# A change to a kernel

A Trainium2 kernel in raw Bass. Each change is traced through the code before it is run; then its result is given, and at the end why.

## The inputs

From the reference program:

~~~python
kernel_name = 'mk_xattn_ffn_d2_seqx_r4_52b75c'
~~~

The reference program's inputs, by name, type and shape:

~~~text
x: float32 [4, 1024, 256]
ctx_1024: float32 [4, 77, 256]
mask_Bx1xSxS2_ik0: int32 [4, 1, 1024, 77]
L0_xattn_W_q: float32 [256, 256]
L0_xattn_W_k: float32 [256, 256]
L0_xattn_W_v: float32 [256, 256]
L0_xattn_W_o: float32 [256, 256]
L0_ffn_w_q: float32 [2048, 256]
L0_ffn_keys: float32 [8, 64, 2, 128]
L0_ffn_expert_down: float32 [4096, 256]
L0_ffn_expert_up: float32 [4096, 256]
L0_ffn_norm_w: float32 [256]
L1_xattn_W_q: float32 [256, 256]
L1_xattn_W_k: float32 [256, 256]
L1_xattn_W_v: float32 [256, 256]
L1_xattn_W_o: float32 [256, 256]
L1_ffn_Wr: float32 [256, 8]
L1_ffn_br: float32 [8]
L1_ffn_W1: float32 [8, 256, 256]
L1_ffn_b1: float32 [8, 256]
L1_ffn_W2: float32 [8, 256, 256]
L1_ffn_b2: float32 [8, 256]
~~~

## The kernel

This version passes the check below. Parts that the changes do not touch are left out, as marked.

~~~python
from contextlib import ExitStack
import concourse.bass as bass
from concourse import mybir
F32 = mybir.dt.float32
BF16 = mybir.dt.bfloat16
F16 = mybir.dt.float16
I32 = mybir.dt.int32
U32 = mybir.dt.uint32
ALU = mybir.AluOpType
ACT = mybir.ActivationFunctionType
AX = mybir.AxisListType
P = 128
D = 256
DC = D // P
B, S, SK = 4, 1024, 77
N = B * S
TILES = N // P
TPB = S // P
H, DK = 16, 16
HU = H // 2
GRP = 4
BANK = 512
LN_EPS = 1e-5
RMS_EPS = 1e-6
PH, NKEYS, TOPK = 8, 64, 8
KS = 8.0
E8, CAP = 8, N // 8
def row_scale(nc, ctx, mv, scale, rms, name):
# ... lines 29 to 33 left out
    a_ready = ctx.enter_context(nc.semaphore(name + "_a_ready"))
    root_ready = ctx.enter_context(nc.semaphore(name + "_root_ready"))
    step = ctx.enter_context(nc.semaphore(name + "_step"))
    rounds = 2 if rms else 1
    def on_vector(dve):
        n = 0
        for k in range(rounds):
            if k == 0:
                dve.tensor_scalar(a[:], var, LN_EPS, None, ALU.add).then_inc(a_ready, 1)
            else:
                dve.tensor_tensor(t[:], scale[:], scale[:], ALU.mult).then_inc(step, 1)
                n += 1
                dve.wait_ge(step, n)
                dve.tensor_tensor(t[:], t[:], var, ALU.mult).then_inc(step, 1)
                n += 1
                dve.wait_ge(step, n)
                dve.tensor_scalar(a[:], t[:], RMS_EPS, None, ALU.add).then_inc(a_ready, 1)
            dve.wait_ge(root_ready, k + 1)
            dve.reciprocal(r[:], root[:]).then_inc(step, 1)
            n += 1
            dve.wait_ge(step, n)
            dve.tensor_tensor(t[:], r[:], r[:], ALU.mult).then_inc(step, 1)
            n += 1
            dve.wait_ge(step, n)
            dve.wait_ge(a_ready, k + 1)
            dve.tensor_tensor(t[:], t[:], a[:], ALU.mult).then_inc(step, 1)
            n += 1
            dve.wait_ge(step, n)
            dve.tensor_scalar(t[:], t[:], -0.5, 1.5, ALU.mult, ALU.add).then_inc(step, 1)
            n += 1
            dve.wait_ge(step, n)
            if k == 0:
                dve.tensor_tensor(scale[:], r[:], t[:], ALU.mult).then_inc(step, 1)
            else:
                dve.tensor_tensor(r[:], r[:], t[:], ALU.mult).then_inc(step, 1)
                n += 1
                dve.wait_ge(step, n)
                dve.tensor_tensor(scale[:], scale[:], r[:], ALU.mult).then_inc(step, 1)
            n += 1
            dve.wait_ge(step, n)
    def on_scalar(act):
        for k in range(rounds):
            act.wait_ge(a_ready, k + 1)
# ... lines 77 to 83 stand in the diff
        def sem(name):
            return ctx.enter_context(nc.semaphore(f"{tag}_{name}"))
        QU = H // GRP
# ... lines 87 to 90 left out
        ident = sb("ident", [P, P])
        bm = sb("bm", [P, HU])
        DR = D if route is None else D + E8
        if early is None:
# ... lines 95 to 98 left out
        wq, wo = (sb(n, [P, DC, DR]) for n in ("wq", "wo"))
# ... lines 100 to 104 left out
        scale = sb("scale", [P, TILES])
        xa = sb("xa", [P, 2, D])
        xr = sb("xr", [P, 2, D])
        if keep is None:
# ... lines 109 to 111 left out
        q_hi, q_lo = sb("q_hi", [P, 2, DC, P], F16), sb("q_lo", [P, 2, DC, P], F16)
        pr = sb("pr", [P, 2, 2, UC * P])
        mx = sb("mx", [P, 2, QU, GRP])
        pT = sb("pT", [P, 2, GROUPS[1], P])
        rs = sb("rs", [P, H])
        o = sb("o", [P, D])
# ... lines 118 to 124 stand in the diff
            rk = sb("rk", [P, DC, B, SK])
            rt = sb("rt", [P, 2, H, 2, DK // 2])
            qr = sb("qr", [P, D])
# ... lines 128 to 131 left out
        def ps(name, shape):
            return ctx.enter_context(nc.psum_tensor(f"{tag}_{name}", shape, F32))
        ps_s = ps("ps_s", [P, 2, BANK])
        ps_t = ps("ps_t", [P, 2, GRP, P])
        ps_m = ps("ps_m", [P, 2, DC, P])
        ps_q = ps("ps_q", [P, 2, DC, P])
        ps_v = ps("ps_v", [P, BANK])
        ps_w = ps("ps_w", [P, BANK])
        q_flat = ps_q[:].rearrange("p a c t -> p (a c t)")
        context_loaded, consts = sem("context_loaded"), sem("consts")
        if fresh:
            fresh_sums, fresh_ready = sem("fresh_sums"), sem("fresh_ready")
            all_loaded = [sem(f"all_loaded{g}") for g in range(4)]
        if rope:
            keys_turned, turned, rotated, qT_ready = (sem(n) for n in ("keys_turned", "turned", "rotated", "qT_ready"))
        if mask is not None:
            mask_ready = sem("mask_ready")
        proj_ready, proj_used, setup_done = (sem(n) for n in ("proj_ready", "proj_used", "setup_done"))
        key_fit, key_split, keys_spread, q_low = (sem(n) for n in ("key_fit", "key_split", "keys_spread", "q_low"))
        zeroed, spread, spread_too = sem("zeroed"), sem("spread"), sem("spread_too")
        xa_loaded = [sem(f"xa_loaded{p}") for p in range(2)]
        xr_loaded = [sem(f"xr_loaded{p}") for p in range(2)]
        stored = [sem(f"stored{p}") for p in range(2)]
        y_ready, yo_ready, yo_copied, q_ready, q_copied = (sem(n) for n in (
            "y_ready", "yo_ready", "yo_copied", "q_ready", "q_copied"))
        s_ready, max_ready, p_ready, pT_ready, pT_copied = (sem(n) for n in (
            "s_ready", "max_ready", "p_ready", "pT_ready", "pT_copied"))
        av_ready, sum_inv, o_ready, out_ready, res_done, stats = (sem(n) for n in (
            "av_ready", "sum_inv", "o_ready", "out_ready", "res_done", "stats"))
# ... lines 161 to 167 stand in the diff
            if route:
# ... lines 169 to 180 stand in the diff
            for h in range(HU):
                cut = min(SK, -(h * SK) % P)
                pieces += [(u, h, k, n) for k, n in ((0, cut), (cut, SK - cut)) if n]
        CUT = len(pieces) * 2 // 3
        def spread_values(eng, part, done):
            eng.wait_ge(zeroed, B)
            eng.wait_ge(proj_used, B)
            for u, h, k, n in part:
                c, at = divmod(h * SK + k, P)
                eng.dma_start(vals_bd[at:at + n, :, u * UC + c, h * (DK + 1):(h + 1) * (DK + 1)],
                              vals[k:k + n, :, u * HU + h, :]).then_inc(done, 16)
# ... lines 192 to 197 stand in the diff
            if early is None:
                sp.dma_start(cT[:], ctxT).then_inc(context_loaded, 16)
                sp.dma_start(wv[:], wvT).then_inc(context_loaded, 16)
                sp.dma_start(wk[:], wkT).then_inc(consts, 16)
            for dst, src in ((bm[:], bmask), (ident[:], ident_d), (wq[:, :, 0:D], wqT), (wo[:, :, 0:D], woT)):
                sp.dma_start(dst, src).then_inc(consts, 16)
            if route:
                sp.dma_start(wq[:, :, D:DR], route.wr_d).then_inc(consts, 16)
# ... lines 206 to 209 left out
            if mask is not None:
                sp.dma_start(identb[:], identb_d).then_inc(consts, 16)
# ... lines 212 to 269 left out
        def _(pe):
            if early is None:
                pe.wait_ge(context_loaded, 32)
            else:
                pe.wait_ge(early.loaded, 16 * len(early.tiles))
# ... lines 275 to 292 left out
            if route:
                route.project(pe, wq, pr, ps_w).then_inc(proj_ready, 1)
# ... lines 295 to 298 left out
            def scores(j, p, k):
# ... lines 300 to 307 left out
                bank = ps_s[:, k % 2, 0:GRP * SK]
# ... lines 309 to 338 left out
            def step(i, t, c):
# ... lines 340 to 360 left out
                if inside(i + 2):
                    if not (isinstance(i, int) and i == -2):
                        pe.wait_ge(q_low, i + 2)
                    if rope:
                        for k in range(DC):
                            last = pe.matmul(q_flat[:, 0:DR], yoT[:, 0, k, :], wq[:, k, :],
                                             start=(k == 0), stop=(k == DC - 1))
                    else:
                        for m in range(DC):
                            for k in range(DC):
                                last = pe.matmul(ps_q[:, 0, m, :], wq[:, k, m * P:(m + 1) * P], yoT[:, 0, k, :],
# ... lines 372 to 376 left out
                if inside(i - 1):
                    if not (isinstance(i, int) and i == 1):
                        pe.wait_ge(res_done, i - 1)
                    if route and i in COUNTED:
                        route.tally(pe, COUNTED[i], ps_w)
                    for k in range(DC):
                        last = pe.matmul(ps_w[:, 0:DR], yoT[:, 1, k, :], wo[:, k, :], start=(k == 0), stop=(k == DC - 1))
                    last.then_inc(out_ready, 1)
                weighted_values(i, 2)
                if rope and inside(i + 2):
                    pe.wait_ge(rotated, i + 3)
                    for k in range(DC):
                        last = pe.transpose(turned_q[:, k, :], qr[:, k * P:(k + 1) * P], ident[:])
# ... lines 390 to 395 stand in the diff
                pe.wait_ge(keys_spread, HU)
            steps(pe, step)
            if route:
                pe.wait_ge(res_done, TILES)
                route.tally(pe, LAST_BATCH, ps_w).then_inc(route.counted, 1)
        @block.scalar
        def _(act):
            for g in range(4 if fresh else 0):
                at = slice(g * TILES // 4, (g + 1) * TILES // 4)
                act.dma_start(x_all[:, at, :], x_in[at].rearrange("t p d -> p t d")).then_inc(all_loaded[g], 16)
            if not fresh:
                scale_act(act)
            def spread_keys():
                act.wait_ge(key_split, DC)
                for h in range(HU):
                    act.activation(keys_bd[:, 0, 0, :, h, :], k_hi[:, 0], ACT.Copy, scale=bm[:, h:h + 1]).then_inc(keys_spread, 1)
# ... lines 412 to 415 left out
            def copy_weights(i, k):
                if inside(i):
                    act.wait_ge(pT_ready, i * QU + k + 1)
                    n = GROUPS[k % 2 + 1] - GROUPS[k % 2]
                    act.activation(pT[:, k % 2, 0:n], ps_t[:, k % 2, 0:n], ACT.Copy).then_inc(pT_copied, 1)
            def exps(j, p, e):
                if inside(j):
                    for k in range(2 * e, 2 * e + 2):
                        act.wait_ge(max_ready, j * QU + k + 1)
                        for h in range(GRP):
                            at = ((k % 2) * GRP + h) * SK
                            last = act.activation(pr[:, p, e, at:at + SK], ps_s[:, k % 2, h * SK:(h + 1) * SK], ACT.Exp,
                                                  scale=-1.0, bias=mx[:, p, k, h:h + 1])
                        last.then_inc(p_ready, 1)
            def step(i, t, c):
                if isinstance(i, int) and i == -3:
                    return
                copy_weights(i, 0)
                copy_weights(i, 1)
                act.wait_ge(yo_ready, i + 3)
                a, b = (0 if inside(i + 2) else 1), (2 if inside(i - 1) else 1)
                act.activation(yoT[:, a:b], ps_m[:, a:b], ACT.Copy).then_inc(yo_copied, 1)
                exps(i + 1, (c + 1) % 2, 0)
                copy_weights(i, 2)
                if not rope and inside(i + 2):
                    act.wait_ge(q_ready, i + 3)
                    act.activation(q_hi[:, c % 2], ps_q[:, 0], ACT.Copy, scale=k_unit[:, 0:1]).then_inc(q_copied, 1)
                copy_weights(i, 3)
                if rope and inside(i + 2):
                    act.wait_ge(qT_ready, i + 3)
                    if isinstance(i, int) and i == -2:
# ... lines 447 to 452 stand in the diff
                act.wait_ge(early.loaded, 16 * len(early.tiles))
                for b in range(B):
                    act.activation(vals_bd[:, b], wk[:, 0, 0:VW].unsqueeze(1).broadcast_to([P, 2 * UC, VW]), ACT.Copy,
                                   scale=0.0).then_inc(zeroed, 1)
# ... lines 457 to 463 left out
        def _(dve):
            def statistics(first, last):
                n = TILES // 4
                for g in range(first, last):
                    dve.wait_ge(all_loaded[g], 16)
                    for i in range(g * n, (g + 1) * n):
                        dve.bn_stats(st_all[:, i, :], x_all[:, i, :]).then_inc(fresh_sums, 1)
                    for i in range(g * n, (g + 1) * n):
                        dve.wait_ge(fresh_sums, i + 1)
                        dve.bn_aggr(mv[:, i, :], st_all[:, i, :]).then_inc(fresh_ready, 1)
            def normalise(j, half, p):
# ... lines 475 to 477 left out
                dve.tensor_scalar(y[:, p, :], xa[:, p, :], mv[:, bass.ds(j, 1), 0], scale[:, bass.ds(j, 1)],
                                  ALU.subtract, ALU.mult).then_inc(y_ready, 1)
# ... lines 480 to 483 left out
            def less_max(j, p, k):
# ... lines 485 to 488 left out
                dve.tensor_reduce(mx[:, p, k], s, AX.X, ALU.min).then_inc(max_ready, 1)
            def rotate(j, p):
# ... lines 491 to 496 left out
                at = bass.ds(j % TPB, 1)
# ... lines 498 to 508 left out
            def low(j, p):
# ... lines 510 to 512 left out
                dve.scalar_tensor_tensor(q_lo[:, p], turned_q if rope else ps_q[:, 0], k_unit[:, 0:1], q_hi[:, p],
                                         ALU.mult, ALU.subtract).then_inc(q_low, 1)
# ... lines 515 to 531 left out
            for c in range(DC):
# ... lines 533 to 555 left out
                dve.tensor_reduce(k_max[:, c:c + 1], k32[c], AX.X, ALU.max, apply_absolute_value=True).then_inc(key_fit, 1)
            dve.wait_ge(key_fit, DC)
            dve.tensor_reduce(k_max[:, DC:DC + 1], k_max[:, 0:DC], AX.X, ALU.max).then_inc(key_fit, 1)
# ... lines 559 to 561 left out
            dve.reciprocal(k_fit[:], k_unit[:]).then_inc(key_fit, 1)
# ... lines 563 to 568 left out
            for c in range(DC):
                dve.scalar_tensor_tensor(k_lo[:, c].rearrange("p b k -> p (b k)"), k32[c], k_fit[:, 0:1],
                                         k_hi[:, c].rearrange("p b k -> p (b k)"), ALU.mult, ALU.subtract).then_inc(key_split, 1)
# ... lines 572 to 580 left out
            if route:
                dve.wait_ge(proj_ready, n + 1)
                dve.tensor_copy(wo[:, :, D:DR], ps_w[:, 0:DC * E8].rearrange("p (c e) -> p c e", c=DC))
                dve.tensor_copy(route.total[:], ps_w[:, DC * E8:(DC + 1) * E8]).then_inc(proj_used, 1)
# ... lines 585 to 592 left out
            def step(i, t, c):
# ... lines 594 to 600 left out
                if inside(i - 1):
# ... lines 602 to 604 left out
                    dve.wait_ge(out_ready, i)
# ... lines 606 to 609 left out
                    dve.tensor_tensor(sums(i - 1, q), ps_w[:, 0:D].unsqueeze(1), xr[:, q:q + 1, :], ALU.add).then_inc(res_done, 1)
# ... lines 611 to 614 left out
                if inside(i):
                    dve.wait_ge(av_ready, i + 1)
                    ov = ps_v[:, 0:H * (DK + 1)].rearrange("p (h e) -> p h e", h=H)
                    dve.reciprocal(rs[:].unsqueeze(2), ov[:, :, DK:DK + 1]).then_inc(sum_inv, 1)
# ... lines 619 to 625 left out
                if inside(i - 1):
                    dve.wait_ge(stats, i * 3 - 2)
                    dve.nop(nofuse=True)
                    dve.bn_aggr(ag[:], st[:]).then_inc(stats, 1)
# ... lines 630 to 635 stand in the diff
                if route and i in CHOSEN:
                    route.logits(dve, CHOSEN[i], mv)
                    route.choose(dve, CHOSEN[i])
# ... lines 639 to 643 left out
            if route:
                dve.wait_ge(stats, TILES * 3)
                route.rates(dve, LAST_BATCH, mv)
                route.logits(dve, LAST_BATCH, mv)
                route.choose(dve, LAST_BATCH)
                dve.wait_ge(route.counted, 1)
                route.take_counts(dve, LAST_BATCH, ps_w)
                route.rank(dve, LAST_BATCH)
                route.place(dve, LAST_BATCH)
KH = PH * TOPK
NF = 32
PARTS = 2
SEL = 2 + PARTS
PAIRS = TILES // 2
WS = 2.0 ** 15
# ... lines 659 to 664 stand in the diff
        self.hid = ctx.enter_context(nc.sbuf_tensor("pb_hid", [P, 2, NF, 2 * P], F32))
        self.nw = ctx.enter_context(nc.sbuf_tensor("pb_nw", [P, DC], F32))
# ... lines 667 to 674 stand in the diff
                (self.raw, a["down"].rearrange("p c f r -> p c (f r)"), self.down_loaded)]
def product_key_experts(nc, x_in, x_out, mv, pk, up_d, ident_d, identh_d, iota8_d, iota_d, also=()):
    with ExitStack() as ctx:
        def sb(name, shape, dt=F32):
            return ctx.enter_context(nc.sbuf_tensor("pe_" + name, shape, dt))
        def sem(name):
            return ctx.enter_context(nc.semaphore("pe_" + name))
        def ps(name, shape, dt=F32):
            return ctx.enter_context(nc.psum_tensor("pe_" + name, shape, dt))
        NS = 2 * PH
        T2 = 2 * P
        NB = P // TB
# ... lines 687 to 703 stand in the diff
        iota8 = sb("iota8", [P, TOPK, TOPK], BF16)
        sim = sb("sim", [P, 2, NS, NKEYS])
        HS = 2 * PH
        top, topi = sb("top", [P, 2 * NS, TOPK]), sb("topi", [P, 2 * NS, TOPK], U32)
# ... lines 708 to 717 left out
        sel = sb("sel", [P, SEL, 2, KH], F16)
        selT = sb("selT", [P, SEL, P, 2], F16)
        iota = sb("iota", [P, P // 2, 2], F16)
        rows = sb("rows", [P, 2, TG, P], F16)
        eq = sb("eq", [P, TG, NF], F16)
        cols = sb("cols", [P, 2, PARTS, TG, NF], F16)
        xr, xo = sb("xr", [P, 2, D]), sb("xo", [P, 2, D])
        st, ag = sb("st", [P, 2, 6]), sb("ag", [P, 2, 2])
        ps_h, ps_w, ps_o = ps("ps_h", [P, 2, 2, T2]), ps("ps_w", [P, 2, NF, TG]), ps("ps_o", [P, 2, D])
# ... lines 727 to 736 stand in the diff
        chain, sel_ready, selT_ready, selT_copied = (sem(n) for n in ("chain", "sel_ready", "selT_ready", "selT_copied"))
        h_ready, hid_ready, one_hot, eq_ready, w_ready, weighted = (sem(n) for n in (
            "h_ready", "hid_ready", "one_hot", "eq_ready", "w_ready", "weighted"))
        out_ready, summed, stats = sem("out_ready"), sem("summed"), sem("stats")
        scale_dve, scale_act = row_scale(nc, ctx, mv, scale, True, "pe_ln")
        STEPS = 13
        block = ctx.enter_context(nc.Block())
# ... lines 744 to 746 left out
        def _(sp):
            sp.dma_start(x[:], pair_of(x_in, 0)).then_inc(x_loaded, 16)
            for dst, src in ((ident, ident_d), (identh, identh_d), (iota8, iota8_d), (iota, iota_d)):
# ... lines 750 to 762 left out
            for m in range(PAIRS - 3):
# ... lines 764 to 766 left out
                for dst, src, done in also[m::PAIRS - 3]:
                    sp.dma_start(dst, src).then_inc(done, 16)
            for m in range(PAIRS - 3, PAIRS):
                store(m)
                if m < PAIRS - 1:
                    residual(m + 1)
# ... lines 773 to 786 stand in the diff
                if not (isinstance(m, int) and m < 2):
                    pe.wait_ge(selT_copied, m - 1)
                elif m == 1:
                    pe.wait_ge(xT_ready, 1)
                for q in range(2):
                    for c in range(DC):
                        last = pe.transpose(ps_t[:, c, q * P:(q + 1) * P], y[:, q, c * P:(c + 1) * P], ident[:])
# ... lines 794 to 804 stand in the diff
                                     start=(k == 0 and n == 0), stop=(k == DC - 1 and n == 2))
                if quarter == 3:
                    last.then_inc(s_ready, 1)
            def hidden(m, p, g):
                if g == 0:
                    pe.wait_ge(x_split, m + 1)
                n = m * HG + g
                if not (isinstance(n, int) and n < 2):
                    pe.wait_ge(hid_ready, n - 1)
                for j in range(2):
                    f = 2 * g + j
                    for c in range(DC):
                        for n, (w_part, x_part) in enumerate(((down_hi, x_hi), (down_hi, x_lo), (down_lo, x_hi))):
# ... lines 818 to 831 left out
            def outputs(m, p, between=None):
# ... lines 833 to 841 left out
                last.then_inc(out_ready, 1)
            def selections(m):
                pe.wait_ge(sel_ready, m + 1)
                pe.wait_ge(xT_ready, m + 2 if not (isinstance(m, int) and m == PAIRS - 1) else PAIRS)
# ... lines 846 to 848 left out
            def step(m, p, turns=True):
                for k in range(NG):
                    weights(m, k)
                    for g in range(k * HG // NG, (k + 1) * HG // NG):
                        hidden(m + 1, 1 - p, g)
                    similarities(m + 1, 1 - p, k * 2 // NG, k % 4)
                if turns:
# ... lines 856 to 873 stand in the diff
            pe.wait_ge(up_loaded, 16)
            step(0, 0)
            step(1, 1)
            with pe.Fori(1, PAIRS // 2 - 1) as mm:
# ... lines 878 to 880 left out
            for k in range(NG):
                weights(PAIRS - 1, k)
# ... lines 883 to 893 stand in the diff
                act.wait_ge(yT_ready, m + 1)
                act.activation(x_hi[:, p], ps_t[:], ACT.Copy, scale=YS)
                act.activation(xT[:, p], ps_t[:], ACT.Copy).then_inc(xT_ready, 1)
            def similarities(m, q):
                i = m * 2 + q
                act.wait_ge(s_ready, i + 1)
                if not (isinstance(m, int) and m == 0):
                    act.wait_ge(chain, (m - 1) * STEPS + 3)
                act.activation(sim[:, q].rearrange("p s k -> p (s k)"), ps_s[:].rearrange("p g n -> p (g n)"),
                               ACT.Copy, scale=back[:, 1:2]).then_inc(sim_ready, 1)
            def gelu(m, p, g):
                if g == 0 and not (isinstance(m, int) and m < 2):
                    act.wait_ge(out_ready, m - 1)
                act.wait_ge(h_ready, m * HG + g + 1)
                act.activation(hid[:, p, 2 * g:2 * g + 2, :], ps_h[:, g % 2], ACT.Gelu,
                               scale=back[:, 0:1]).then_inc(hid_ready, 1)
            def selections(m):
                act.wait_ge(selT_ready, m + 1)
                if not (isinstance(m, int) and m == 0):
                    act.wait_ge(one_hot, m * NG)
                act.activation(selT[:], ps_sel.unsqueeze(3).broadcast_to([P, SEL, P, 2]), ACT.Copy).then_inc(selT_copied, 1)
            def step(m, p, turns=True):
                for g in range(HG):
                    gelu(m + 1, 1 - p, g)
                    if g == HG // 2 - 1:
                        similarities(m + 1, 0)
                similarities(m + 1, 1)
                if turns:
# ... lines 922 to 932 stand in the diff
            for g in range(HG):
                gelu(0, 0, g)
# ... lines 935 to 937 left out
            with act.Fori(1, PAIRS // 2 - 1) as mm:
                for p in range(2):
                    step(mm * 2 + p, p)
# ... lines 941 to 956 stand in the diff
                dve.wait_ge(x_loaded, m * 16 + 16)
                if not (isinstance(m, int) and m == 0):
                    dve.wait_ge(yT_ready, m)
                for q in range(2):
                    i = m * 2 + q
                    last = dve.tensor_scalar(y[:, q, :], x[:, q, :], mv[:, bass.ds(i, 1), 0], scale[:, bass.ds(i, 1)],
                                             ALU.subtract, ALU.mult)
                last.then_inc(y_ready, 1)
            def winners(m, p):
# ... lines 966 to 971 left out
                for q in range(2):
                    dve.wait_ge(sim_ready, m * 2 + q + 1)
# ... lines 974 to 1020 left out
                dve.scalar_tensor_tensor(kind(1), far[:], -float(NF), ij[:, 1], ALU.mult, ALU.add).then_inc(sel_ready, 1)
                assert n[0] == STEPS, n[0]
            def expand(m, k):
# ... lines 1024 to 1031 left out
                at = slice(k * TG, (k + 1) * TG)
                narrow, wide = [P, TG, NF // 2, 2], [P, TG, P // 2, 2]
                halves = eq[:].rearrange("p t (a b) -> p t a b", b=2)
                dve.tensor_tensor(halves, selT[:, 1, at].unsqueeze(2).broadcast_to(narrow),
                                  iota[:, 0:NF // 2].unsqueeze(1).broadcast_to(narrow), ALU.is_equal).then_inc(eq_ready, 1)
# ... lines 1037 to 1044 left out
            def weigh(m, p, k):
# ... lines 1046 to 1048 left out
                for q in range(2):
                    v = hid[:, p, :, q * P + k * TG:q * P + (k + 1) * TG]
                    dve.tensor_tensor(v, v, ps_w[:, q], ALU.mult).then_inc(weighted, 1)
            def finish(m, p):
                dve.wait_ge(out_ready, m + 1)
# ... lines 1054 to 1069 left out
            def step(m, p, before=True, turns=True, follows=True):
                if turns:
                    norm(m + 2)
                expand(m, 0)
                for k in range(NG):
                    if k < NG - 1:
                        expand(m, k + 1)
                    weigh(m, p, k)
                    if k == 6 and before:
                        finish(m - 1, 1 - p)
                if follows:
                    winners(m + 1, 1 - p)
                if turns:
                    split(m + 2, p)
            def split(m, p):
                dve.wait_ge(xT_ready, m + 1)
# ... lines 1086 to 1110 stand in the diff
            step(1, 1)
            with dve.Fori(1, PAIRS // 2 - 1) as mm:
                for p in range(2):
# ... lines 1114 to 1120 left out
BATCHES = ((0, 14), (14, 24), (24, 28), (28, 32))
# ... lines 1122 to 1128 left out
class Routed:
    def __init__(self, nc, ctx, filled, slots_d, wr_d, wo_d):
        def sb(name, shape):
            return ctx.enter_context(nc.sbuf_tensor("rd_" + name, shape, F32))
# ... lines 1133 to 1136 left out
        self.ident, self.upper, self.ones = sb("ident", [P, P]), sb("upper", [P, P]), sb("ones", [P, P])
# ... lines 1138 to 1140 left out
        self.loaded, self.small_loaded = (ctx.enter_context(nc.semaphore("rd_" + n)) for n in ("loaded", "small_loaded"))
        self.spread, self.mean2, self.scale, self.va, self.half, self.t, self.dm = (sb(n, [P, TILES]) for n in (
            "spread", "mean2", "scale", "va", "half", "t", "dm"))
        self.total = sb("total", [P, E8])
        self.part, self.raw, self.lg, self.d, self.ex, self.eq, self.oh = (sb(n, [P, TILES, E8]) for n in (
            "part", "raw", "lg", "d", "ex", "eq", "oh"))
# ... lines 1147 to 1150 left out
        self.mx, self.se, self.gate, self.first, self.ranks, self.keep, self.slot = (sb(n, [P, TILES]) for n in (
            "mx", "se", "gate", "first", "rank", "keep", "slot"))
        self.put = ctx.enter_context(nc.sbuf_tensor("rd_put", [P, TILES], U32))
        self.ones_ready, self.chain, self.d_ready, self.ex_ready, self.oh_ready, self.counted, self.put_ready, self.scattered = (
            ctx.enter_context(nc.semaphore("rd_" + n)) for n in (
# ... lines 1156 to 1159 left out
        self.taken_loaded = [ctx.enter_context(nc.semaphore(f"rd_taken_loaded{e}")) for e in range(EARLY)]
# ... lines 1161 to 1169 left out
    def batch(self, b, t):
        lo, hi = BATCHES[b]
# ... lines 1172 to 1191 left out
    def rates(self, dve, b, mv):
        at = slice(*BATCHES[b])
        scale, va, half, t = self.scale[:, at], self.va[:, at], self.half[:, at], self.t[:, at]
# ... lines 1195 to 1202 left out
    def logits(self, dve, b, mv):
        lo, hi = BATCHES[b]
        at, wide = slice(lo, hi), [P, hi - lo, E8]
# ... lines 1206 to 1215 left out
    def choose(self, dve, b):
        lo, hi = BATCHES[b]
        at, wide = slice(lo, hi), [P, hi - lo, E8]
# ... lines 1219 to 1221 left out
        dve.tensor_tensor(d, self.lg[:, at], mx.unsqueeze(2).broadcast_to(wide), ALU.subtract).then_inc(self.d_ready, 1)
# ... lines 1223 to 1225 left out
        dve.tensor_tensor(self.oh[:, at], first.unsqueeze(2).broadcast_to(wide), iota_b, ALU.is_equal).then_inc(self.oh_ready, 1)
    def exps(self, act, b):
        at = slice(*BATCHES[b])
        act.wait_ge(self.d_ready, b + 1)
        act.activation(self.ex[:, at], self.d[:, at], ACT.Exp).then_inc(self.ex_ready, 1)
    def tally(self, pe, b, ps):
        lo, hi = BATCHES[b]
# ... lines 1233 to 1242 left out
    def rank(self, dve, b):
        lo, hi = BATCHES[b]
        at, n = slice(lo, hi), hi - lo
# ... lines 1246 to 1259 left out
    def place(self, dve, b):
        at = slice(*BATCHES[b])
        pos, rank, keep, slot = self.batch(b, self.pos), self.ranks[:, at], self.keep[:, at], self.slot[:, at]
# ... lines 1263 to 1281 left out
    def loads(self, a):
        names = ("br", "ident", "upper", "iota_e", "number", "b1", "b2")
        here = (self.br, self.ident, self.upper, self.iota, self.number, self.b1, self.b2)
        loads = [(t[:], a[n], self.small_loaded) for n, t in zip(names, here)]
        for e in range(E8):
            loads += [(t[:, e], a[n][:, e], self.loaded) for n, t in (("w1", self.w1), ("w2", self.w2))]
        self.needed, self.count = len(names), len(loads) - len(names)
        return loads
def routed_experts(nc, out, mv, slots_d, rd):
    with ExitStack() as ctx:
        def sb(name, shape, dt=F32):
            return ctx.enter_context(nc.sbuf_tensor("re_" + name, shape, dt))
        def sem(name):
            return ctx.enter_context(nc.semaphore("re_" + name))
        def ps(name, shape, dt=F32):
            return ctx.enter_context(nc.psum_tensor("re_" + name, shape, dt))
        ST = CAP // P
        ident, scattered = rd.ident, rd.scattered
        b1, b2, w1, w2 = rd.b1, rd.b2, rd.w1, rd.w2
        taken = rd.taken + [sb(f"taken{e}", [P, ST, ROW]) for e in range(EARLY, E8)]
        back = sb("back", [P, E8, ST], U32)
# ... lines 1303 to 1305 left out
        taken_loaded = rd.taken_loaded + [sem(f"taken_loaded{e}") for e in range(EARLY, E8)]
        in_ready, t_ready, t_copied, h_ready, h_copied, e_ready, biased, e_done = (sem(n) for n in (
            "in_ready", "t_ready", "t_copied", "h_ready", "h_copied", "e_ready", "biased", "e_done"))
        returned = [sem(f"returned{p}") for p in range(2)]
# ... lines 1310 to 1362 left out
        def _(act):
            act.wait_ge(rd.small_loaded, 16 * rd.needed)
            def turned(e):
                act.wait_ge(t_ready, e + 1)
                act.activation(eT[:, e % 2], ps_t[:], ACT.Copy).then_inc(t_copied, 1)
# ... lines 1368 to 1411 left out
class Early:
    def __init__(self, nc, ctx):
        shapes = (("cT", [P, DC, B * SK]), ("wv", [P, DC, D]), ("wk", [P, DC, D]), ("wkr", [P, DC, D]))
        self.tiles = [ctx.enter_context(nc.sbuf_tensor("ea_" + n, s, F32)) for n, s in shapes]
        self.loaded = ctx.enter_context(nc.semaphore("ea_loaded"))
    def loads(self, *sources):
        return [(t[:], src, self.loaded) for t, src in zip(self.tiles, sources)]
def program(nc, x, ctxT, mask, a0, a1, pk, me, c, out):
    def rows(name):
        return nc.dram_tensor(name, [TILES, P, D], F32).ap()
    x1, x2 = rows("x1"), rows("x2")
    slots_d = nc.dram_tensor("slots_d", [E8 * CAP, ROW], F32).ap()
    with ExitStack() as ctx:
        filled = ctx.enter_context(nc.semaphore("rd_filled"))
        mv = ctx.enter_context(nc.sbuf_tensor("mv", [P, TILES, 2], F32))
# ... lines 1427 to 1433 stand in the diff
                                + early.loads(ctxT, a1[2], a1[1], a1[4]))
        rd = Routed(nc, ctx, filled, slots_d, me["wr"], me["a1_on"])
        attention(nc, "a1", x2, out, mv[:], ctxT, *a1[:4], c["bmask"], c["ident"],
                  rope=(c["cos_k"], c["sin_k"], c["cos_q"], c["sin_q"]), mask=mask, identb_d=c["identb"], keep=rd.rows,
                  late=rd.loads(me), route=rd, early=early)
        routed_experts(nc, out, mv[:], slots_d, rd)
# ... lines 1440 to 1506 left out
~~~

## The check

Each version is built for the chip and then run in the instruction-level simulator with its race detector on. The run must end, and the outputs must be finite and agree with the reference within bounds. A version can fail by a data race, a semaphore race, a deadlock, NaN or inf, wrong values, a read of memory that it has not written, or a refusal by the build. The simulator fills memory that was never written with NaN and refuses most reads of bytes that still belong to an earlier tile.

## Change 1, to the kernel above

~~~diff
--- before.py
+++ after.py
@@ -77,7 +77,7 @@
             act.activation(root[:], a[:], ACT.Sqrt).then_inc(root_ready, 1)
     return on_vector, on_scalar
 def attention(nc, tag, x_in, x_out, mv, ctxT, wqT, wkT, wvT, woT, bmask, ident_d, rope=None, mask=None,
-              identb_d=None, keep=None, also=(), late=(), fresh=False, route=None, early=None):
+              identb_d=None, keep=None, also=(), late=(), fresh=False, route=None, early=None, prep=None):
     with ExitStack() as ctx:
         def sb(name, shape, dt=F32):
             return ctx.enter_context(nc.sbuf_tensor(f"{tag}_{name}", shape, dt))
@@ -118,7 +118,7 @@
         st = sb("st", [P, 6])
         ag = sb("ag", [P, 2])
         if fresh:
-            x_all, st_all = sb("x_all", [P, TILES, D]), sb("st_all", [P, TILES, 6])
+            x_all, st_all = prep.x_all, sb("st_all", [P, TILES, 6])
         if rope:
             cos_k, sin_k = sb("cos_k", [P, SK]), sb("sin_k", [P, SK])
             cos, sin = sb("cos", [P, TPB, DK // 2]), sb("sin", [P, TPB, 2, DK // 2])
@@ -161,7 +161,6 @@
         scale_dve, scale_act = row_scale(nc, ctx, mv, scale, False, tag + "_ln")
         NCONST = 4 + (4 if rope else 1) + (1 if mask is not None else 0) + (2 if route else 0)
         NXA = 16 * (2 if mask is not None else 1)
-        FIRST, LAST = 2, TILES - 5
         def inside(k):
             return not isinstance(k, int) or 0 <= k < TILES
         def steps(eng, step):
@@ -169,12 +168,7 @@
                 for i in range(-1, TILES + 1):
                     step(i, 0, i)
                 return
-            for i in range(-3, FIRST):
-                step(i, 0, i)
-            with eng.Fori(FIRST // 2, (LAST + 1) // 2) as t:
-                for c in range(2):
-                    step(t * 2 + c, t, c)
-            for i in range(LAST + 1, TILES + 1):
+            for i in range(-3, TILES + 1):
                 step(i, 0, i)
         pieces = []
         for u in range(2):
@@ -192,6 +186,7 @@
         def sums(i, p):
             return xo[:, p:p + 1, :] if keep is None else keep[:, bass.ds(i, 1), 0:D]
         turned_q = ps_q[:, 1] if route is None else ps_m[:, 0]
+        spare = ps_q[:, 1].rearrange("p c t -> p (c t)")
         block = ctx.enter_context(nc.Block())
         @block.sync
         def _(sp):
@@ -390,6 +385,8 @@
                     last.then_inc(qT_ready, 1)
                 scores(i + 1, (c + 1) % 2, 3)
                 weighted_values(i, 3)
+                if prep:
+                    prep.products(pe, i, spare, ident)
             if route:
                 step(-2, 0, -2)
                 pe.wait_ge(setup_done, 1)
@@ -447,6 +444,8 @@
                         act.wait_ge(key_fit, DC + 3)
                     act.activation(q_hi[:, c % 2], turned_q, ACT.Copy, scale=k_unit[:, 0:1]).then_inc(q_copied, 1)
                 exps(i + 1, (c + 1) % 2, 1)
+                if prep:
+                    prep.copies(act, i, spare)
                 if route and i - 1 in CHOSEN:
                     route.exps(act, CHOSEN[i - 1])
             if early is not None:
@@ -630,6 +629,8 @@
                     dve.wait_ge(stats, i * 3 - 1)
                     dve.nop(nofuse=True)
                     dve.tensor_copy(mv[:, bass.ds(i - 1, 1), :], ag[:].unsqueeze(1)).then_inc(stats, 1)
+                if prep:
+                    prep.on_vector(dve, i, spare)
                 if route and i in RATED:
                     dve.wait_ge(stats, i * 3)
                     route.rates(dve, RATED[i], mv)
@@ -659,6 +660,10 @@
 YS, DS = 2.0 ** 11, 2.0 ** 14
 TG = 16
 TB = 8
+PIECES = 4
+PIECE = NF * P // PIECES
+FOUND = DC * PIECES + 7
+FOLD_AT, MOST_AT, SPLIT_AT = 4, 15, 19
 class ProductKeys:
     def __init__(self, nc, ctx):
         NS = 2 * PH
@@ -667,8 +672,103 @@
         self.wq = self.hid[:, 0, 0:NS, :]
         self.kT = self.hid[:, 0, NS:NS + NS * NKEYS // (2 * P), :].rearrange("p a (b k) -> p (a b) k", k=NKEYS)
         self.raw = self.hid[:, 1].rearrange("p f t -> p (f t)").rearrange("p (c n) -> p c n", c=DC)
+        self.fold = self.hid[:, 0, NS + NS // 4:NS + NS // 4 + NS * NKEYS * DC // (2 * P), :].rearrange("p a b -> p (a b)")
         self.keys_loaded = ctx.enter_context(nc.semaphore("pb_keys_loaded"))
         self.down_loaded = ctx.enter_context(nc.semaphore("pb_down_loaded"))
+        def sb(name, shape, dt=F32):
+            return ctx.enter_context(nc.sbuf_tensor("pb_" + name, shape, dt))
+        self.halves = sb("halves", [P, 2, DC, NF, P], F16)
+        self.x_all = self.halves[:].rearrange("p h c f r -> p (h c f r)").bitcast(F32).rearrange("p (t d) -> p t d", t=TILES)
+        self.fold_hi, self.fold_lo = sb("fold_hi", [P, DC * NS * NKEYS], F16), sb("fold_lo", [P, DC * NS * NKEYS], F16)
+        self.parts, self.fold_parts, self.peak, self.peaks = (sb(n, [P, k]) for n, k in (
+            ("parts", DC * PIECES), ("fold_parts", 2), ("peak", DC), ("peaks", 2)))
+        self.most, self.one_row = sb("most", [1, 2]), sb("one_row", [1, P])
+        self.unit, self.fit, self.back, self.to_fit = (sb(n, [P, 2]) for n in ("unit", "fit", "back", "to_fit"))
+        self.fold_ready, self.fold_copied, self.found, self.most_ready, self.fit_ready, self.hi_ready, self.lo_ready = (
+            ctx.enter_context(nc.semaphore("pb_" + n)) for n in (
+                "fold_ready", "fold_copied", "found", "most_ready", "fit_ready", "hi_ready", "lo_ready"))
+    def products(self, pe, i, bank, ident):
+        r = i - FOLD_AT
+        if 0 <= r < 2 * PIECES:
+            if r == 0:
+                pe.wait_ge(self.keys_loaded, 48)
+            else:
+                pe.wait_ge(self.fold_copied, r)
+            c, g = divmod(r, PIECES)
+            for s in range(4):
+                last = pe.matmul(bank[:, s * NKEYS:(s + 1) * NKEYS], self.wq[:, 4 * g + s, c * P:(c + 1) * P],
+                                 self.kT[:, 4 * g + s, :], start=True, stop=True)
+            last.then_inc(self.fold_ready, 1)
+        if i == MOST_AT:
+            pe.wait_ge(self.found, FOUND)
+            for k in range(2):
+                last = pe.transpose(bank[0:1, k * P:(k + 1) * P], self.peaks[:, k:k + 1], ident[:])
+            last.then_inc(self.most_ready, 1)
+        if i == MOST_AT + 2:
+            pe.wait_ge(self.found, FOUND + 1)
+            pe.matmul(bank[:, 0:2], self.one_row[:], self.most[:], start=True, stop=True).then_inc(self.most_ready, 1)
+    def copies(self, act, i, bank):
+        r = i - FOLD_AT
+        if 0 <= r < 2 * PIECES:
+            act.wait_ge(self.fold_ready, r + 1)
+            act.activation(self.fold[:, r * 4 * NKEYS:(r + 1) * 4 * NKEYS], bank, ACT.Copy,
+                           scale=self.nw[:, r // PIECES:r // PIECES + 1]).then_inc(self.fold_copied, 1)
+        n = i - SPLIT_AT
+        if 0 <= n < 2 + DC * PIECES:
+            if n == 0:
+                act.wait_ge(self.fit_ready, 1)
+            hi, lo, full, scale = self.piece(n)
+            act.activation(hi, full, ACT.Copy, scale=scale).then_inc(self.hi_ready, 1)
+    def piece(self, n):
+        at = slice((n % 2) * PIECE, (n % 2 + 1) * PIECE)
+        if n < 2:
+            return self.fold_hi[:, at], self.fold_lo[:, at], self.fold[:, at], self.fit[:, 1:2]
+        c, j = divmod(n - 2, PIECES)
+        at = slice(j * PIECE, (j + 1) * PIECE)
+        hi, lo = (self.halves[:, h, c].rearrange("p f r -> p (f r)")[:, at] for h in range(2))
+        return hi, lo, self.raw[:, c, at], self.to_fit[:, c:c + 1]
+    def on_vector(self, dve, i, bank):
+        r = i - FOLD_AT
+        if r == 0:
+            dve.memset(self.one_row[:], 1.0).then_inc(self.found, 1)
+            dve.wait_ge(self.down_loaded, 16)
+        if 0 <= r < DC * PIECES:
+            c, j = divmod(r, PIECES)
+            dve.tensor_reduce(self.parts[:, r:r + 1], self.raw[:, c, j * PIECE:(j + 1) * PIECE], AX.X, ALU.max,
+                              apply_absolute_value=True).then_inc(self.found, 1)
+        k = r - DC * PIECES
+        if 0 <= k < 2:
+            dve.wait_ge(self.fold_copied, 2 * PIECES)
+            dve.tensor_reduce(self.fold_parts[:, k:k + 1], self.fold[:, k * PIECE:(k + 1) * PIECE], AX.X, ALU.max,
+                              apply_absolute_value=True).then_inc(self.found, 1)
+        if k == 2:
+            dve.wait_ge(self.found, DC * PIECES + 3)
+            dve.tensor_reduce(self.peak[:], self.parts[:].rearrange("p (c j) -> p c j", c=DC), AX.X, ALU.max).then_inc(self.found, 1)
+            dve.tensor_reduce(self.peaks[:, 1:2], self.fold_parts[:], AX.X, ALU.max).then_inc(self.found, 1)
+            dve.wait_ge(self.found, DC * PIECES + 5)
+            dve.tensor_tensor(self.peak[:], self.peak[:], self.nw[:], ALU.mult).then_inc(self.found, 1)
+            dve.wait_ge(self.found, DC * PIECES + 6)
+            dve.tensor_reduce(self.peaks[:, 0:1], self.peak[:], AX.X, ALU.max, apply_absolute_value=True).then_inc(self.found, 1)
+        if i == MOST_AT + 1:
+            dve.wait_ge(self.most_ready, 1)
+            dve.tensor_reduce(self.most[:], bank[0:1, 0:2 * P].rearrange("p (k n) -> p k n", k=2), AX.X, ALU.max).then_inc(self.found, 1)
+        if i == MOST_AT + 3:
+            dve.wait_ge(self.most_ready, 2)
+            dve.tensor_scalar(self.unit[:], bank[:, 0:2], 1e-30, 1.0 / DS, ALU.max, ALU.mult).then_inc(self.found, 1)
+            dve.wait_ge(self.found, FOUND + 2)
+            dve.reciprocal(self.fit[:], self.unit[:]).then_inc(self.found, 1)
+            dve.tensor_scalar(self.back[:], self.unit[:], 1.0 / YS, None, ALU.mult)
+            dve.wait_ge(self.found, FOUND + 3)
+            dve.tensor_scalar(self.to_fit[:], self.nw[:], self.fit[:, 0:1], None, ALU.mult).then_inc(self.fit_ready, 1)
+        n = i - SPLIT_AT - 1
+        if 0 <= n < 2 + DC * PIECES:
+            dve.wait_ge(self.hi_ready, n + 1)
+            if n == 0:
+                dve.wait_ge(self.fit_ready, 1)
+            hi, lo, full, scale = self.piece(n)
+            dve.scalar_tensor_tensor(lo, full, scale, hi, ALU.mult, ALU.subtract).then_inc(self.lo_ready, 1)
+        if n == 2 + DC * PIECES:
+            dve.wait_ge(self.lo_ready, 2 + DC * PIECES)
     def loads(self, a):
         return [(self.wq, a["w_q"], self.keys_loaded), (self.kT, a["keysT"], self.keys_loaded),
                 (self.nw[:], a["norm_w"], self.keys_loaded),
@@ -687,17 +787,12 @@
         NG = P // TG
         BPG = NB // NG
         HG = NF // 2
-        down_hi, down_lo = sb("down_hi", [P, DC, NF, P], F16), sb("down_lo", [P, DC, NF, P], F16)
+        down_hi, down_lo = pk.halves[:, 0], pk.halves[:, 1]
         up = sb("up", [P, NF, D])
-        fold_hi, fold_lo = sb("fold_hi", [P, DC, NS * NKEYS], F16), sb("fold_lo", [P, DC, NS * NKEYS], F16)
+        fold_hi, fold_lo = (t[:].rearrange("p (c n) -> p c n", c=DC) for t in (pk.fold_hi, pk.fold_lo))
         xT = sb("xT", [P, 2, DC, T2])
         x_hi, x_lo = sb("x_hi", [P, 2, DC, T2], F16), sb("x_lo", [P, 2, DC, T2], F16)
-        hid, nw, wq, kT, raw = pk.hid, pk.nw, pk.wq, pk.kT, pk.raw
-        fold = hid[:, 0, NS + NS // 4:NS + NS // 4 + NS * NKEYS * DC // T2, :].rearrange("p a b -> p (a b)")
-        peak, peaks, most = sb("peak", [P, DC]), sb("peaks", [P, 2]), sb("most", [1, 2])
-        one_row = sb("one_row", [1, P])
-        unit, fit, back = sb("unit", [P, 2]), sb("fit", [P, 2]), sb("back", [P, 2])
-        to_fit = sb("to_fit", [P, DC])
+        hid, back = pk.hid, pk.back
         ident, identh = sb("ident", [P, P]), sb("identh", [P, P], F16)
         scale = sb("scale", [P, TILES])
         x, y = sb("x", [P, 2, D]), sb("y", [P, 2, D])
@@ -727,10 +822,7 @@
         ps_s, ps_t = ps("ps_s", [P, 2, BANK]), ps("ps_t", [P, DC, T2])
         ps_sel = ps_t[:].rearrange("p c t -> p (c t)").bitcast(F16)[:, 0:SEL * P].rearrange("p (k t) -> p k t", k=SEL)
         consts, up_loaded = sem("consts"), sem("up_loaded")
-        limit, most_ready, fit_ready, hi_ready, down_split, x_split = (sem(n) for n in (
-            "limit", "most_ready", "fit_ready", "hi_ready", "down_split", "x_split"))
-        fit_step = sem("fit_step")
-        fold_ready, fold_copied, fold_split = sem("fold_ready"), sem("fold_copied"), sem("fold_split")
+        x_split = sem("x_split")
         x_loaded, xr_loaded, stored = sem("x_loaded"), sem("xr_loaded"), sem("stored")
         y_ready, yT_ready, xT_ready, s_ready, sim_ready = (sem(n) for n in (
             "y_ready", "yT_ready", "xT_ready", "s_ready", "sim_ready"))
@@ -773,14 +865,6 @@
             sp.wait_ge(stored, 16 * PAIRS)
         @block.tensor
         def _(pe):
-            pe.wait_ge(pk.keys_loaded, 48)
-            for c in range(DC):
-                if c:
-                    pe.wait_ge(fold_copied, c)
-                for s in range(NS):
-                    last = pe.matmul(ps_s[:, s // PH, (s % PH) * NKEYS:(s % PH + 1) * NKEYS],
-                                     wq[:, s, c * P:(c + 1) * P], kT[:, s, :], start=True, stop=True)
-                last.then_inc(fold_ready, 1)
             pe.wait_ge(consts, 16 * 4)
             def turn(m):
                 pe.wait_ge(y_ready, m + 1)
@@ -794,11 +878,8 @@
                 last.then_inc(yT_ready, 1)
             def similarities(m, p, q, quarter):
                 i = m * 2 + q
-                if quarter == 0:
-                    if isinstance(i, int) and i == 0:
-                        pe.wait_ge(fold_split, 1)
-                    else:
-                        pe.wait_ge(sim_ready, i)
+                if quarter == 0 and not (isinstance(i, int) and i == 0):
+                    pe.wait_ge(sim_ready, i)
                 g, k = divmod(quarter, DC)
                 for n, (x_part, w_part) in enumerate(((x_hi, fold_hi), (x_lo, fold_hi), (x_hi, fold_lo))):
                     last = pe.matmul(ps_s[:, g, :], x_part[:, p, k, q * P:(q + 1) * P], w_part[:, k, g * BANK:(g + 1) * BANK],
@@ -856,18 +937,11 @@
                     turn(m + 2)
                 outputs(m, p, between=lambda: selections(m + 1))
             turn(0)
-            pe.wait_ge(limit, 4)
-            for k in range(2):
-                last = pe.transpose(ps_o[0:1, 0, k * P:(k + 1) * P], peaks[:, k:k + 1], ident[:])
-            last.then_inc(most_ready, 1)
-            pe.wait_ge(limit, 5)
-            pe.matmul(ps_o[:, 1, 0:2], one_row[:], most[:], start=True, stop=True).then_inc(most_ready, 1)
             pe.wait_ge(x_split, 1)
             for q in range(2):
                 for quarter in range(4):
                     similarities(0, 0, q, quarter)
             turn(1)
-            pe.wait_ge(down_split, 1)
             for g in range(HG):
                 hidden(0, 0, g)
             selections(0)
@@ -883,11 +957,6 @@
             outputs(PAIRS - 1, 1)
         @block.scalar
         def _(act):
-            act.wait_ge(pk.keys_loaded, 48)
-            for c in range(DC):
-                act.wait_ge(fold_ready, c + 1)
-                act.activation(fold[:, c * NS * NKEYS:(c + 1) * NS * NKEYS], ps_s[:].rearrange("p g n -> p (g n)"), ACT.Copy,
-                               scale=nw[:, c:c + 1]).then_inc(fold_copied, 1)
             scale_act(act)
             act.wait_ge(consts, 16 * 4)
             def turned(m, p):
@@ -922,11 +991,6 @@
                     turned(m + 2, p)
                 selections(m + 1)
             turned(0, 0)
-            act.wait_ge(fit_ready, 1)
-            act.activation(fold_hi[:].rearrange("p c n -> p (c n)"), fold, ACT.Copy, scale=fit[:, 1:2]).then_inc(hi_ready, 1)
-            for c in range(DC):
-                act.activation(down_hi[:, c].rearrange("p f r -> p (f r)"), raw[:, c], ACT.Copy,
-                               scale=to_fit[:, c:c + 1]).then_inc(hi_ready, 1)
             for q in range(2):
                 similarities(0, q)
             turned(1, 1)
@@ -941,16 +1005,6 @@
             step(PAIRS - 2, 0, turns=False)
         @block.vector
         def _(dve):
-            dve.memset(one_row[:], 1.0).then_inc(limit, 1)
-            dve.wait_ge(pk.down_loaded, 16)
-            dve.tensor_reduce(peak[:], raw, AX.X, ALU.max, apply_absolute_value=True).then_inc(limit, 1)
-            dve.wait_ge(limit, 2)
-            dve.wait_ge(pk.keys_loaded, 48)
-            dve.tensor_tensor(peak[:], peak[:], nw[:], ALU.mult).then_inc(fit_step, 1)
-            dve.wait_ge(fit_step, 1)
-            dve.tensor_reduce(peaks[:, 0:1], peak[:], AX.X, ALU.max, apply_absolute_value=True).then_inc(limit, 1)
-            dve.wait_ge(fold_copied, DC)
-            dve.tensor_reduce(peaks[:, 1:2], fold, AX.X, ALU.max, apply_absolute_value=True).then_inc(limit, 1)
             scale_dve(dve)
             dve.wait_ge(consts, 16 * 4)
             def norm(m):
@@ -1086,25 +1140,7 @@
                 dve.scalar_tensor_tensor(x_lo[:, p], xT[:, p], YS, x_hi[:, p], ALU.mult, ALU.subtract).then_inc(x_split, 1)
             norm(0)
             norm(1)
-            dve.wait_ge(most_ready, 1)
-            dve.tensor_reduce(most[:], ps_o[0:1, 0, 0:2 * P].rearrange("p (k n) -> p k n", k=2), AX.X, ALU.max).then_inc(limit, 1)
-            dve.wait_ge(most_ready, 2)
-            dve.tensor_scalar(unit[:], ps_o[:, 1, 0:2], 1e-30, 1.0 / DS, ALU.max, ALU.mult).then_inc(fit_step, 1)
-            dve.wait_ge(fit_step, 2)
-            dve.reciprocal(fit[:], unit[:]).then_inc(fit_step, 1)
-            dve.tensor_scalar(back[:], unit[:], 1.0 / YS, None, ALU.mult)
-            dve.wait_ge(fit_step, 3)
-            dve.tensor_scalar(to_fit[:], nw[:], fit[:, 0:1], None, ALU.mult).then_inc(fit_ready, 1)
-            dve.wait_ge(fit_ready, 1)
-            dve.wait_ge(hi_ready, 1)
-            dve.scalar_tensor_tensor(fold_lo[:].rearrange("p c n -> p (c n)"), fold, fit[:, 1:2],
-                                     fold_hi[:].rearrange("p c n -> p (c n)"), ALU.mult, ALU.subtract).then_inc(fold_split, 1)
             split(0, 0)
-            for c in range(DC):
-                dve.wait_ge(hi_ready, c + 2)
-                last = dve.scalar_tensor_tensor(down_lo[:, c].rearrange("p f r -> p (f r)"), raw[:, c], to_fit[:, c:c + 1],
-                                                down_hi[:, c].rearrange("p f r -> p (f r)"), ALU.mult, ALU.subtract)
-            last.then_inc(down_split, 1)
             winners(0, 0)
             split(1, 1)
             step(0, 0, before=False)
@@ -1427,7 +1463,7 @@
         early = Early(nc, ctx)
         with ExitStack() as first_half:
             pb = ProductKeys(nc, first_half)
-            attention(nc, "a0", x, x1, mv[:], ctxT, *a0, c["bmask"], c["ident"], also=pb.loads(pk), fresh=True)
+            attention(nc, "a0", x, x1, mv[:], ctxT, *a0, c["bmask"], c["ident"], also=pb.loads(pk), fresh=True, prep=pb)
             product_key_experts(nc, x1, x2, mv[:], pb, pk["up"], c["ident"], c["identh"], c["iota8"], c["iota"],
                                 also=[(slots_d[k * CAP:(k + 1) * CAP, :], me["blank"].broadcast_to([CAP, ROW]), filled)
                                       for k in range(E8)]
~~~

### Trace

1. Hunks in order.
- `attention` gains `prep`, and `x_all` becomes `prep.x_all`.
- `FIRST, LAST` and the `Fori` go; every tile step is unrolled from -3 to 32.
- `spare` is `ps_q[:, 1]` flattened, 256 fp32 columns.
- PE, ACT and DVE steps end with `prep.products`, `prep.copies` and `prep.on_vector`.
- Constants are added: PIECES 4, PIECE 1024, FOUND 15, steps 4, 15 and 19.
- `ProductKeys` gains the halves, folds, small tiles and seven semaphores.
- `product_key_experts` takes those tiles and loses its fold, limit, fit and split code, with the matching semaphores.
- `program` passes `prep=pb`.

2. Sizes. `halves` is 2·2·32·128·2 = 32768 B per partition. `x_all` is 32·256·4 = 32768 B, so the bitcast view `(t d)` with t=32 gives d=256. `fold` starts at row 16+4 = 20 and takes 16·64·2/256 = 8 rows, 2048 elements, clear of `kT` (rows 16 to 19) and `wq` (0 to 15). PIECE = 32·128/4 = 1024, so two fold pieces and 2·4 raw pieces cover everything. The attention phase grows by `fold_hi`/`fold_lo`, 8192 B, plus under 1 KiB; the full total cannot be formed, and the second phase holds what it held, plus the small `parts` and `fold_parts`.

3. Fold arithmetic. At r=0, c=0, g=0: entries 0..3 of `wq` and `kT` go to columns 0..255 of `spare`, then to `fold[:, 0:256]`, scaled by `nw[:, 0:1]`. At r=5: c=1, g=1, entries 4..7, `fold[:, 1280:1536]`, which is c·1024 + 4·64, the old layout. At r=7, columns 1792..2047. PE waits `fold_copied >= r` before each overwrite, and ACT waits `fold_ready >= r+1`. The loads of `wq`, `kT` and `nw` are covered by `keys_loaded, 48`; ACT inherits it through `fold_ready`.

4. `found` counts. Memset 1; parts at steps 4..11 bring 9; fold parts at steps 12 and 13 bring 11, matching `DC * PIECES + 3`. At step 14, two reduces give 13 (`+ 5`), the multiply 14 (`+ 6`), the last reduce 15 = FOUND. `most` gives 16 = FOUND+1, `unit` 17, `fit` 18. All increments are from DVE, so no other engine can satisfy a wait early. `nw` is read by DVE after `fold_copied, 8`, which stands after the keys load.

5. Could a new wait close a cycle? PE step 15 needs DVE step 14; DVE 16 needs PE 15; PE 17 needs DVE 16; DVE 18 needs PE 17; ACT 19 needs DVE 18; DVE 20 needs ACT 19. Each points to an earlier step. PE step 5 needs ACT step 4's copy, and ACT step 4 needs PE step 4's end. The last ACT piece n=9 is at step 28 and the last DVE piece at 29; step 30 waits `lo_ready, 10`, exactly ten increments. These all fit before 32. Where SP issues the `also` loads, needed from step 4, is in lines left out.

6. Does `halves` overwrite live `x_all` data? The first ACT write to `halves` is n=2 at step 21, after `fit_ready`. The DVE `bn_stats` increments `fresh_sums` and the same DVE waits `fresh_sums` before `bn_aggr`, well before it raises `fit_ready`, provided the statistics are called before the steps; the call sites are not printed. `scale_dve` turns all of `mv` into `scale` at once, so the statistics have to be complete before normalising. `raw` (`hid[:, 1]`) and `fold` are separate storage from `halves`.

7. Accumulation in `ps_q`. Its size is 2·2·128·4 = 2048 B, so `spare` and the query half share one bank. A `start=True` matmul into `spare` clears the bank's written bits. Query groups run k=0..1 with start and stop earlier in the same PE step, and matmuls stay in program order, so no group is open when `products` runs. Old sums are not erased, only bits, so values stay right.

8. Can two engines meet in that bank? ACT's `q_hi` read precedes `copy_weights(i, 3)` on ACT, and `weighted_values(i, 3)` presumably waits for that copy, though its body is not printed. DVE's `low` reads `ps_q[:, 0]` after `q_copied`, but PE waits for that `q_low` only in step i+1: `pe.wait_ge(q_low, i + 2)`. Its place in the DVE step is not printed. Unless other hidden waits order it, PE writes `spare` while DVE reads the first half: disjoint bytes, same bank. The Trainium skill's PSUM page says such accesses collide on the chip by bank and quadrant. The tail reads at DVE steps 16 and 18 raise the same question against the next query projection. Whether either pair is really unordered depends on unprinted waits, so this remains an open risk and not a shown failure.

9. Byte-level ordering of `spare`: fold writes wait for copies; the transposes at step 15 follow FOUND, which follows `fold_copied, 8`; the step-17 matmul waits for FOUND+1, after DVE's read. All closed.

10. Same-engine reads on DVE. `unit` is followed by a wait at FOUND+2 before `reciprocal` and `back`; `fit` by FOUND+3 before `to_fit`. `lo` pieces wait `hi_ready, n+1` and, at n=0, `fit_ready`. `parts` and `fold_parts` are waited for at 11.

11. Removed waits. `fold_split` and `down_split` guarded PE reads of the halves. Now DVE waits for `lo_ready, 10` inside the attention block, and ACT's high halves are covered by `hi_ready, 10`; PE reads them in the following block, as `mv` and `x1` are handed over. `gelu(0, 0, 0)` overwrites `wq` storage, whose last PE reads raised `fold_ready, 8` and were consumed. `hid[:, 1]` was last read by the n=9 pieces, both waited for. `back` is written by DVE ahead of `to_fit`, whose `fit_ready` ACT waited for. `ps_s` no longer holds the fold, so the first similarities need no wait for it.

12. Names and operands. `fold_hi[:, k, ...]` works on the rearranged view, and `down_hi` is `pk.halves[:, 0]`, shape [P, DC, NF, P]. Vector reads one PSUM input per instruction. The transpose of a `[P, 1]` column goes to one partition, as in the removed code. `FIRST`/`LAST` have no printed remaining use.

13. Weighing. Counts, layouts and handovers close. The riskiest access is the PE write into `spare`, in the bank with live queries; its bytes are closed by `pe.wait_ge(self.fold_copied, r)`, while bank exclusion is not fully closed by printed lines. The forecast is a pass, with a bank race as the main alternative.

Verdict before the run: it passes the check (chance of passing: 64 in 100).

### Result

The version failed with a data race.

~~~text
PsumBankConflict: PSUM bank conflict (core 0): PE WRITE(a0_ps_q) and the earlier DVE READ(a0_ps_q) both use PSUM bank 5, partitions 0-31, and nothing orders them: the earlier instruction is DVE instruction #167 and engine PE is only synchronized with DVE instructions through #164.
Prior Instruction I-3507 : DVE TensorScalarPtr wait:S[a0_q_copied]>=7 out=[dt.float16@a0_q_lo_set:[[512, 128], [1, 256]]] in=[dt.float32@a0_ps_q_set:[[512, 128], [1, 256]], dt.float32@a0_k_unit_set:[[1, 128], [1, 1]], dt.float16@a0_q_hi_set:[[512, 128], [1, 256]]] op0=AluOpType.mult reverse0=False op1=AluOpType.subtract reverse1=False apply_transpose=False is_tensor_scalar_addr=False is_scalar_tensor_tensor=True is_tensor_tensor_scan=False negate_second_output=False  update:S[a0_q_low]++1
Current Instruction I-520 :  PE Matmult wait:S[pb_keys_loaded]>=48 out=[dt.float32@a0_ps_q_set+256:[[512, 128], [1, 64]]] in=[dt.float32@pb_hid_set+4096:[[16384, 128], [1, 64]], dt.float32@pb_hid_set:[[16384, 128], [1, 128]]] start_tensor_calc=True stop_tensor_calc=True tile_size=(128, 128) tile_position=(0, 0) 
~~~

## Trying a fix

Step 8 found this fault: PE writes `spare` while DVE's `low` may still read `ps_q[:, 0]`. The message's wait `a0_q_copied` >= 7 marks j = 6, hence i = 4 = `FOLD_AT`; DVE #167 is unordered because PE knows only #164. The reads at steps 16 and 18, which it also questioned, need waits too.

~~~diff
--- before.py
+++ after.py
@@ -357,4 +357,6 @@
                     if not (isinstance(i, int) and i == -2):
                         pe.wait_ge(q_low, i + 2)
+                        if prep and i in (MOST_AT + 2, MOST_AT + 4):
+                            pe.wait_ge(prep.found, FOUND + (i - MOST_AT) // 2)
                     if rope:
                         for k in range(DC):
@@ -387,4 +389,6 @@
                 weighted_values(i, 3)
                 if prep:
+                    if FOLD_AT <= i <= MOST_AT + 2:
+                        pe.wait_ge(q_low, i + 3)
                     prep.products(pe, i, spare, ident)
             if route:
~~~

`q_low` reaches i + 3 only after the low half of query i + 2, so the writes to `spare`, and ACT's reads behind `fold_ready`, follow it. PE steps 17 and 19 wait for `found` 16 and 17 before projecting, covering both DVE tail reads. A cycle is the new risk, but DVE #167 ran before the first fold matmul. ACT's fold reads against the next projection likely rest on the unprinted `yo_copied` wait. A fault in the later handover could still show. Chance of passing: 82 in 100.

The patched version passed the check.

The pass confirms that `q_low` at `i + 3` orders the reported pair. The patch cures the fault and orders slightly more than it needs: PE waits for `low` at steps 4 to 17, also at 12 to 14 and 16, where `products` writes nothing. The cause says the reads of steps 16 and 18 "need waits too"; no run tested those waits alone, and left-out waits may already order them. The patched version was not run on a chip.

## Why change 1 failed

The deciding rule is on the Trainium skill's PSUM page: two engines that use one bank and quadrant have to be ordered, even on disjoint bytes. If the two overlap on a chip, that page gives `PSUM_COLLISION` and mostly wrong data for the reader. Before the change the printed PE write to `ps_q` was the query projection, behind `pe.wait_ge(q_low, i + 2)`, and the fold went to `ps_s` in the later block.

The trace in hindsight. Step 8 found the exact pair and left it open to hidden waits; step 13 then forecast a pass. The printed `pe.wait_ge(q_low, i + 2)`, which step 8 quoted, pointed the other way: it protects the next step's projection, and no printed wait protects a write at the end of this step.

Step 3 checked only overwrites of `spare`, and its claim holds. The step 5 query projection writes the same bank before `pe.wait_ge(self.fold_copied, r)`, but it reads `yoT`, which ACT writes in step 5, after its step 4 fold copy. The PE wait for that `yoT` copy is not printed; if it is there, it orders this pair.

Step 8 also asked about the DVE reads of steps 16 and 18. In the patched version PE waits for `found` before the query projections of steps 17 and 19, which orders both.

To carry over. When a change puts scratch data in the unused half of a PSUM bank, check every access to either half against the accesses of other engines to both halves in the same quadrants, reads against reads included. A wait that comes only in the next step does not cover a write at the end of this one.
